# A change to a kernel

A Trainium2 kernel in Tile. Each change is traced through the code before it is run; then its result is given, and at the end why.

## The inputs

From the reference program:

~~~python
kernel_name = 'mk_recurrent_d2_jaxref_r4_4890a3'
~~~

The reference program's inputs, by name, type and shape:

~~~text
L0_attn_x: float32 [4, 1024, 512]
L0_attn_Wqkv: float32 [512, 1536]
L0_attn_bqkv: float32 [1536]
L0_attn_Wout: float32 [512, 512]
L0_attn_bout: float32 [512]
L0_attn_slopes: float32 [16]
L0_ffn_w_fc: float32 [2048, 512]
L0_ffn_w_proj: float32 [512, 2048]
L1_attn_wq: float32 [512, 512]
L1_attn_wk: float32 [512, 512]
L1_attn_wv: float32 [512, 512]
L1_attn_wo: float32 [512, 512]
L1_ffn_wq_gate: int32 [1408, 512]
L1_ffn_s_gate: float32 [1408]
L1_ffn_wq_up: int32 [1408, 512]
L1_ffn_s_up: float32 [1408]
L1_ffn_wq_down: int32 [512, 1408]
L1_ffn_s_down: float32 [512]
~~~

## The kernel

This version passes the check below. Parts that the changes do not touch are left out, as marked.

~~~python
# ... lines 1 to 4 stand in the diff
import concourse.tile as tile
from concourse import mybir
from concourse.masks import make_identity
# ... lines 8 to 13 stand in the diff
P = 128
B, N, D = 4, 1024, 512
NT = B * N
H, HD = 16, 32
KD = D // P
NTILE = NT // P
BLK = 512
TPB = BLK // P
NBLK = NT // BLK
FF0 = 2048
FF1 = 1408
NH1 = FF1 // P
QB = 128.0
QEPS = 1e-6
@with_exitstack
def kernel_body(ctx, tc, ins, out):
# ... lines 30 to 46 stand in the diff
    nc.vector.memset(ones, 1.0)
    eps5 = const.tile([P, 1], F32, tag="eps5", name="eps5")
# ... lines 49 to 54 stand in the diff
    def moments(pool, src, dst, name):
        n = src.shape[1] // 512
        bs = pool.tile([P, n, 6], F32, tag=f"bs{n}", name=f"bs_{name}")
        for c in range(n):
            nc.vector.bn_stats(bs[:, c, :], src[:, c * 512 : (c + 1) * 512])
        nc.vector.bn_aggr(dst, bs.rearrange("p c s -> p (c s)"))
    def inv_std(v, eps):
        nc.scalar.activation(v, v, AF.Sqrt, bias=eps)
        nc.vector.reciprocal(v, v)
    def transpose_to(dst, src, name, on_scalar):
        t = tr(f"tr_{name}")
        for k in range(4):
            nc.tensor.transpose(t[:, k, :], src[:, k * P : (k + 1) * P], ident)
        if on_scalar:
            nc.scalar.copy(dst, t)
        else:
            nc.vector.tensor_copy(dst, t)
    with ExitStack() as es:
        wp = es.enter_context(tc.tile_pool(name="a0w", bufs=1, reuse_waits="tile"))
        p2 = es.enter_context(tc.tile_pool(name="a0", bufs=2, reuse_waits="tile"))
        xt = {}
        def load_x(blk):
            for i in range(TPB):
                t = blk * TPB + i
                xt[t] = p2.tile([P, D], F32, tag="x", name=f"x0_{t}", bufs=6)
                nc.sync.dma_start(out=xt[t], in_=x_t[t])
        load_x(0)
        wqkv = []
        for k in range(KD):
            w = wp.tile([P, 3 * D], F32, tag=f"wqkv{k}", name=f"wqkv{k}")
            nc.sync.dma_start(out=w, in_=ins["Wqkv"][k * P : (k + 1) * P, :])
            wqkv.append(w)
        bqk = wp.tile([P, 8], F32, tag="bqk", name="bqk")
        nc.sync.dma_start(out=bqk, in_=ins["bqk"])
        vb = wp.tile([P, D], F32, tag="vb", name="vb")
        nc.sync.dma_start(out=vb, in_=ins["bv"].partition_broadcast(P))
        slb = wp.tile([P, H], F32, tag="slb", name="slb")
        nc.sync.dma_start(out=slb, in_=ins["slopes"].partition_broadcast(P))
        slp = wp.tile([P, 4], F32, tag="slp", name="slp")
        nc.sync.dma_start(out=slp, in_=ins["slopes_p"])
        bdmask = wp.tile([P, P], F32, tag="bdmask", name="bdmask")
        nc.sync.dma_start(out=bdmask, in_=ins["c_bdmask"])
        kj = wp.tile([P, 1], F32, tag="kj", name="kj")
        nc.sync.dma_start(out=kj, in_=ins["c_kj"])
        boutb = wp.tile([P, D], F32, tag="boutb", name="boutb")
        nc.sync.dma_start(out=boutb, in_=ins["bout"].partition_broadcast(P))
        wout = wp.tile([P, KD, D], F32, tag="wout", name="wout")
        nc.sync.dma_start(out=wout, in_=ins["Wout"].rearrange("(k p) n -> p k n", p=P))
        dec = wp.tile([P, H, P], F32, tag="dec", name="dec")
        qdec = wp.tile([P, 4, P], F32, tag="qdec", name="qdec")
        kdec = wp.tile([P, H], F32, tag="kdec", name="kdec")
        blkdec = wp.tile([P, 4], F32, tag="blkdec", name="blkdec")
        with tc.tile_pool(name="decw", bufs=1) as dp:
            cst = dp.tile([P, 3, P], F32, tag="cst", name="cst")
            nc.sync.dma_start(out=cst, in_=ins["c_decay"])
            nc.vector.tensor_scalar(slb, slb, -1.0, None, ALU.mult)
            nc.vector.tensor_scalar(slp, slp, -1.0, None, ALU.mult)
            for h in range(H):
                nc.scalar.activation(dec[:, h, :], cst[:, 0, :], AF.Exp, scale=slb[:, h : h + 1])
            nc.vector.tensor_tensor(
                dec, dec, cst[:, 1, None, :].to_broadcast([P, H, P]), ALU.mult
            )
            for g in range(4):
                nc.scalar.activation(qdec[:, g, :], cst[:, 2, :], AF.Exp, scale=slp[:, g : g + 1])
            nc.scalar.activation(kdec, slb, AF.Exp, scale=kj)
            nc.scalar.activation(blkdec, slp, AF.Exp, scale=float(P))
        state = [wp.tile([P, TPB + 1, P], F32, tag=f"st{g}", name=f"state{g}") for g in range(4)]
        def prep(blk):
            st = st0[blk]
            xnT = p2.tile([P, KD, BLK], F32, tag="xnT", name=f"xnT0_{blk}")
            for i in range(TPB):
                t = blk * TPB + i
                moments(p2, xt[t], st[:, i, 0:2], f"a{t}")
            inv_std(st[:, :, 1], eps5)
            for i in range(TPB):
                t = blk * TPB + i
                xn = p2.tile([P, D], F32, tag="xn", name=f"xn0_{t}")
                nc.vector.tensor_scalar(
                    xn, xt.pop(t), st[:, i, 0:1], st[:, i, 1:2], ALU.subtract, ALU.mult
                )
                moments(p2, xn, st[:, i, 2:4], f"b{t}")
                transpose_to(xnT[:, :, i * P : (i + 1) * P], xn, f"x0_{t}", True)
            inv_std(st[:, :, 3], eps6)
            return xnT
        def values(blk, xnT):
            v = p2.tile([P, TPB, D], F32, tag="v", name=f"v0_{blk}", bufs=1)
            for i in range(TPB):
                a = acc(f"v0ps_{blk}_{i}")
                for k in range(KD):
                    nc.tensor.matmul(
                        a, lhsT=xnT[:, k, i * P : (i + 1) * P], rhs=wqkv[k][:, 2 * D : 3 * D],
                        start=(k == 0), stop=(k == KD - 1),
                    )
                nc.vector.tensor_tensor(v[:, i, :], a, vb, ALU.add)
            return v
        def project(blk, g, xnT, v):
            nm = f"{blk}_{g}"
            qT = p2.tile([P, BLK], F32, tag="qT", name=f"qT0_{nm}")
            kT = p2.tile([P, BLK], F32, tag="kT", name=f"kT0_{nm}")
            for which, dst in ((1, kT), (0, qT)):
                a = acc(f"qk0_{nm}_{which}")
                c0 = which * D + g * P
                for k in range(KD):
                    nc.tensor.matmul(
                        a, lhsT=wqkv[k][:, c0 : c0 + P], rhs=xnT[:, k, :],
                        start=(k == 0), stop=(k == KD - 1),
                    )
                b0 = which * 4 + g
                nc.scalar.activation(dst, a, AF.Identity, bias=bqk[:, b0 : b0 + 1])
            qd = p2.tile([P, TPB, P], F32, tag="qd", name=f"qd0_{nm}")
            nc.gpsimd.tensor_tensor(
                qd, qT.rearrange("p (c i) -> p c i", i=P),
                qdec[:, g, None, :].to_broadcast([P, TPB, P]), ALU.mult,
            )
            kps = tr(f"k0t_{nm}")
            for i in range(TPB):
                nc.tensor.transpose(kps[:, i, :], kT[:, i * P : (i + 1) * P], ident)
            kd = p2.tile([P, TPB, P], F32, tag="kd", name=f"kd0_{nm}")
            nc.vector.tensor_tensor(
                kd.rearrange("p c (r d) -> p c r d", d=HD),
                kps.rearrange("p c (r d) -> p c r d", d=HD),
                kdec[:, None, 4 * g : 4 * g + 4, None].to_broadcast([P, TPB, 4, HD]),
                ALU.mult,
            )
            u = acc(f"u0_{nm}")
            for i in range(TPB):
# ... lines 181 to 186 left out
            if not fresh:
                nc.gpsimd.tensor_copy(s[:, 0, :], s[:, TPB, :])
            nc.vector.tensor_tensor(
                s[:, 1:, :], u.rearrange("p (c e) -> p c e", e=P),
                bdmask[:, None, :].to_broadcast([P, TPB, P]), ALU.mult,
            )
            for i in range(1 if fresh else 0, TPB):
                nc.vector.scalar_tensor_tensor(
                    s[:, i + 1, :], s[:, i, :], blkdec[:, g : g + 1], s[:, i + 1, :],
                    ALU.mult, ALU.add,
                )
            return qT, kT, qd
        def attend(blk, g, v, qT, kT, qd):
            nm = f"{blk}_{g}"
            fresh = blk % 2 == 0
            pts = []
            for pair in range(2):
                sc = big(f"sc0_{nm}_{pair}")
                for rr in range(2):
                    r0 = (2 * pair + rr) * HD
                    for i in range(TPB):
                        nc.tensor.matmul(
                            sc[:, rr, i * P : (i + 1) * P],
                            lhsT=kT[r0 : r0 + HD, i * P : (i + 1) * P],
                            rhs=qT[r0 : r0 + HD, i * P : (i + 1) * P],
                            start=True, stop=True,
                        )
                pt = p2.tile([P, 2, TPB, P], F32, tag="pt", name=f"pt0_{nm}_{pair}", bufs=3)
                h0 = 4 * g + 2 * pair
                for rr in range(2):
                    nc.vector.tensor_tensor(
                        pt[:, rr], sc[:, rr].rearrange("p (c i) -> p c i", i=P),
                        dec[:, h0 + rr, None, :].to_broadcast([P, TPB, P]), ALU.mult,
                    )
                pts.append(pt)
            o = acc(f"o0_{nm}")
            for i in range(TPB):
                cols = slice(i * P, (i + 1) * P)
                first = fresh and i == 0
                if not first:
                    nc.tensor.matmul(
                        o[:, cols], lhsT=state[g][:, i, :], rhs=qd[:, i, :], start=True, stop=False
                    )
                for r in range(4):
                    h = 4 * g + r
                    nc.tensor.matmul(
                        o[r * HD : (r + 1) * HD, cols],
                        lhsT=v[:, i, h * HD : (h + 1) * HD], rhs=pts[r // 2][:, r % 2, i, :],
                        start=first, stop=True,
                    )
            oT = p2.tile([P, BLK], F32, tag="oT", name=f"oT0_{nm}", bufs=5)
            nc.scalar.copy(oT, o)
            return oT
        def output(blk, oTs):
            for i in range(TPB):
                a = acc(f"wo0_{blk}_{i}")
# ... lines 243 to 247 left out
                nc.vector.tensor_tensor(xs[blk * TPB + i], a, boutb, ALU.add)
        xnT = prep(0)
        for blk in range(NBLK):
            if blk + 1 < NBLK:
                load_x(blk + 1)
            v = values(blk, xnT)
            nxt = project(blk, 0, xnT, v)
            oTs = []
            xnT_next = None
            for g in range(4):
                cur = nxt
                if g < 3:
                    nxt = project(blk, g + 1, xnT, v)
                elif blk + 1 < NBLK:
                    xnT_next = prep(blk + 1)
                oTs.append(attend(blk, g, v, *cur))
            output(blk, oTs)
            xnT = xnT_next
    with ExitStack() as es:
        wp = es.enter_context(tc.tile_pool(name="f0w", bufs=1, reuse_waits="tile"))
        p2 = es.enter_context(tc.tile_pool(name="f0", bufs=2, reuse_waits="tile"))
        nfc, npj = KD, FF0 // P
        wfc = [wp.tile([P, FF0], F32, tag=f"wfc{k}", name=f"wfc{k}") for k in range(nfc)]
        wpj = [wp.tile([P, 4, D], F32, tag=f"wpj{k}", name=f"wpj{k}") for k in range(npj // 4)]
# ... lines 272 to 278 left out
        def ternarize(tiles, name):
            part = wp.tile([P, 4], F32, tag=f"part_{name}", name=f"part_{name}")
            for k, w in enumerate(tiles):
                nc.vector.tensor_reduce(
                    part[:, k : k + 1], w, AX.X, ALU.add, apply_absolute_value=True
                )
            tot = acc(f"tot_{name}")
            nc.tensor.matmul(tot[:, :4], lhsT=ones, rhs=part, start=True, stop=True)
            gam = wp.tile([P, 4], F32, tag=f"gam_{name}", name=f"gam_{name}")
            nc.vector.tensor_reduce(gam[:, 0:1], tot[:, :4], AX.X, ALU.add)
            nc.vector.tensor_scalar(gam[:, 0:1], gam[:, 0:1], 1.0 / (FF0 * D), None, ALU.mult)
            nc.vector.tensor_scalar(gam[:, 1:2], gam[:, 0:1], QEPS, 0.5, ALU.add, ALU.mult)
            nc.vector.tensor_scalar(gam[:, 2:3], gam[:, 1:2], -1.0, None, ALU.mult)
            nc.vector.tensor_scalar(gam[:, 3:4], gam[:, 0:1], 1.0 / QB, None, ALU.mult)
            for k, w in enumerate(tiles):
                neg = p2.tile([P, FF0], F32, tag="h", name=f"neg_{name}_{k}", bufs=3)
                nc.vector.tensor_scalar(neg, w, gam[:, 2:3], None, ALU.is_lt)
                nc.vector.scalar_tensor_tensor(w, w, gam[:, 1:2], neg, ALU.is_gt, ALU.subtract)
            return gam[:, 3:4]
        def quantize(xv, gam):
            nc.vector.tensor_reduce(gam[:, 0:1], xv, AX.X, ALU.max, apply_absolute_value=True)
            nc.vector.reciprocal(gam[:, 1:2], gam[:, 0:1])
            nc.vector.tensor_scalar(xv, xv, gam[:, 1:2], QB, ALU.mult, ALU.mult)
            nc.vector.tensor_scalar(xv, xv, QB - QEPS, -QB + QEPS, ALU.min, ALU.max)
        x0 = {}
        def load_x0(t):
            x0[t] = p2.tile([P, D], F32, tag="x", name=f"x0f_{t}", bufs=3)
            nc.sync.dma_start(out=x0[t], in_=x_t[t])
        load_x0(0)
        g_fc = ternarize(wfc, "fc")
        g_pj = ternarize([w.rearrange("p c n -> p (c n)") for w in wpj], "pj")
        def norm_in(t):
            st = st0[t // TPB]
            i = t % TPB
            xq = p2.tile([P, D], F32, tag="xq", name=f"xq_{t}")
            nc.gpsimd.tensor_scalar(
                xq, x0[t], st[:, i, 0:1], st[:, i, 1:2], ALU.subtract, ALU.mult
            )
            nc.vector.tensor_scalar(xq, xq, st[:, i, 2:3], st[:, i, 3:4], ALU.subtract, ALU.mult)
            gam = p2.tile([P, 3], F32, tag="gam1", name=f"gam1_{t}", bufs=3)
            quantize(xq, gam)
            nc.vector.tensor_scalar(gam[:, 2:3], gam[:, 0:1], g_fc, None, ALU.mult)
            xqT = p2.tile([P, KD, P], F32, tag="xqT", name=f"xqT_{t}")
            transpose_to(xqT, xq, f"xq_{t}", True)
            return xqT, gam[:, 2:3]
        def fc(t, xqT, sc):
            h = p2.tile([P, FF0], F32, tag="h", name=f"h_{t}", bufs=3)
            for half in range(2):
                a = big(f"fc_{t}_{half}")
                for c in range(2):
                    c0 = (2 * half + c) * 512
                    for k in range(KD):
                        nc.tensor.matmul(
                            a[:, c, :], lhsT=xqT[:, k, :], rhs=wfc[k][:, c0 : c0 + 512],
                            start=(k == 0), stop=(k == KD - 1),
                        )
                nc.scalar.activation(
                    h[:, half * 1024 : (half + 1) * 1024], a.rearrange("p c n -> p (c n)"),
                    AF.Gelu, scale=sc,
                )
            mv = p2.tile([P, 2], F32, tag="mv", name=f"mv_{t}", bufs=3)
            moments(p2, h, mv, f"h{t}")
            inv_std(mv[:, 1:2], eps6)
            nc.vector.tensor_scalar(h, h, mv[:, 0:1], mv[:, 1:2], ALU.subtract, ALU.mult)
            gam = p2.tile([P, 3], F32, tag="gam2", name=f"gam2_{t}", bufs=3)
            quantize(h, gam)
            nc.vector.tensor_scalar(gam[:, 2:3], gam[:, 0:1], g_pj, 0.5, ALU.mult, ALU.mult)
            return h, gam[:, 2:3]
        def proj(t, h, hsc):
            def hT_of(q):
                hT = p2.tile([P, 4, P], F32, tag="hT", name=f"hT0_{t}_{q}", bufs=4)
                transpose_to(hT, h[:, q * 512 : (q + 1) * 512], f"h_{t}_{q}", q % 2 == 0)
                return hT
            d = acc(f"pj_{t}")
            hT = hT_of(0)
            for q in range(4):
                nxt = hT_of(q + 1) if q < 3 else None
                for c in range(4):
                    nc.tensor.matmul(
                        d, lhsT=hT[:, c, :], rhs=wpj[q][:, c, :],
                        start=(q == 0 and c == 0), stop=(q == 3 and c == 3),
                    )
                hT = nxt
            th = p2.tile([P, D], F32, tag="th", name=f"th0_{t}")
            nc.scalar.activation(th, d, AF.Tanh, scale=hsc)
# ... lines 364 to 369 stand in the diff
            if t + 1 < NTILE:
                load_x0(t + 1)
            hq = fc(t, *cur)
            if t + 1 < NTILE:
                cur = norm_in(t + 1)
            if pending is not None:
# ... lines 376 to 386 stand in the diff
            nc.sync.dma_start(out=W[n], in_=ins[n + "T"].rearrange("(k p) n -> p k n", p=P))
        rot = wp.tile([P, P], F32, tag="rot", name="rot")
# ... lines 389 to 469 stand in the diff
                        a, lhsT=yT[g, qh][:, c0 : c0 + P], rhs=W["wo"][:, g, :],
# ... lines 471 to 526 stand in the diff
        nc.sync.dma_start(out=sg, in_=ins["s_gate"])
        su = wp.tile([P, NH1], F32, tag="su", name="su")
        nc.sync.dma_start(out=su, in_=ins["s_up"])
        sdb = wp.tile([P, D], F32, tag="sdb", name="sdb")
        nc.sync.dma_start(out=sdb, in_=ins["s_down"].partition_broadcast(P))
        sg2 = wp.tile([P, NH1], F32, tag="sg2", name="sg2")
        nc.vector.tensor_scalar(sg2, sg, 0.5, None, ALU.mult)
        sgu = wp.tile([P, NH1], F32, tag="sgu", name="sgu")
        nc.vector.tensor_tensor(sgu, sg2, su, ALU.mult)
        wg, wu, wd = [], [], []
        for c in range(NH1):
            for n, lst in (("gate", wg), ("up", wu)):
                q = p2.tile([P, KD, P], I32, tag="wint", name=f"{n}_int{c}", bufs=4)
                nc.sync.dma_start(
                    out=q,
                    in_=ins[f"wq_{n}T"][:, c * P : (c + 1) * P].rearrange("(k p) n -> p k n", p=P),
                )
                w = wp.tile([P, KD, P], F32, tag=f"w{n}{c}", name=f"w{n}{c}")
                nc.vector.tensor_scalar(w, q, -128.0, None, ALU.add)
                lst.append(w)
        for c in range(NH1):
            q = p2.tile([P, D], I32, tag="wint", name=f"down_int{c}", bufs=4)
            nc.sync.dma_start(out=q, in_=ins["wq_downT"][c * P : (c + 1) * P, :])
# ... lines 550 to 563 stand in the diff
        def gated(blk, xnT):
            hs = []
            for c in range(NH1):
                gu = big(f"gu_{blk}_{c}")
                for n, w in enumerate((wg, wu)):
                    for k in range(KD):
                        nc.tensor.matmul(
                            gu[:, n, :], lhsT=w[c][:, k, :], rhs=xnT[:, k, :],
                            start=(k == 0), stop=(k == KD - 1),
                        )
                h = p2.tile([P, BLK], F32, tag="h", name=f"h1_{blk}_{c}", bufs=14)
                nc.scalar.activation(h, gu[:, 0, :], AF.Tanh, scale=sg2[:, c : c + 1])
                nc.vector.scalar_tensor_tensor(h, h, 1.0, gu[:, 0, :], ALU.add, ALU.mult)
                nc.vector.scalar_tensor_tensor(
                    h, h, sgu[:, c : c + 1], gu[:, 1, :], ALU.mult, ALU.mult
                )
                hs.append(h)
            return hs
        def down(blk, hs):
            for i in range(TPB):
                t = blk * TPB + i
                s = p2.tile([P, D], F32, tag="s", name=f"s1_{t}")
                nc.sync.dma_start(out=s, in_=s1_t[t])
                d = acc(f"dn_{t}")
                for c in range(NH1):
                    nc.tensor.matmul(
                        d, lhsT=hs[c][:, i * P : (i + 1) * P], rhs=wd[c],
                        start=(c == 0), stop=(c == NH1 - 1),
                    )
                th = p2.tile([P, D], F32, tag="th", name=f"th1_{t}")
# ... lines 594 to 600 stand in the diff
            hs = gated(blk, xnT)
            if blk + 1 < NBLK:
                xnT = prep2(blk + 1)
            down(blk, hs)
def _constants():
    f32 = np.float32
    j = np.arange(P)
    diff = j[None, :] - j[:, None]
    decay = np.stack([np.maximum(diff, 0), diff >= 0, np.broadcast_to(j, (P, P))], 1).astype(f32)
    bdmask = (j[:, None] // HD == j[None, :] // HD).astype(f32)
    kj = (P - j).astype(f32)[:, None]
    half, quarter = HD // 2, HD // 4
    rot = np.zeros((P, P), f32)
    inv = (f32(1.0) / f32(10000.0) ** (np.arange(0, HD, 2, dtype=f32) / f32(HD))).astype(f32)
    ang = np.arange(N, dtype=f32)[:, None] * inv[None, :]
    rope = np.zeros((P, 2, N), f32)
    for f in range(P):
        i = f % HD
        if i >= half:
            rope[f, 0] = 1.0
            continue
        low = i < quarter
        rot[f + quarter if low else f - quarter, f] = 1.0
        rope[f, 0] = np.cos(ang[:, i])
        rope[f, 1] = -np.sin(ang[:, i]) if low else np.sin(ang[:, i])
    return {"c_decay": decay, "c_bdmask": bdmask, "c_kj": kj, "c_rot": rot, "c_rope": rope}
def kernel(
    L0_attn_x, L0_attn_Wqkv, L0_attn_bqkv, L0_attn_Wout, L0_attn_bout, L0_attn_slopes,
    L0_ffn_w_fc, L0_ffn_w_proj, L1_attn_wq, L1_attn_wk, L1_attn_wv, L1_attn_wo,
    L1_ffn_wq_gate, L1_ffn_s_gate, L1_ffn_wq_up, L1_ffn_s_up, L1_ffn_wq_down, L1_ffn_s_down,
):
    import concourse.bacc as bacc
    from concourse.bass_utils import run_bass_kernel_spmd
    a = np.asarray
    bqkv = a(L0_attn_bqkv)
    given = {
        "x": a(L0_attn_x).reshape(NT, D),
        "Wqkv": a(L0_attn_Wqkv),
        "bqk": bqkv[: 2 * D].reshape(8, P).T,
        "bv": bqkv[2 * D :],
        "Wout": a(L0_attn_Wout),
        "bout": a(L0_attn_bout),
        "slopes": a(L0_attn_slopes),
        "slopes_p": np.repeat(a(L0_attn_slopes), HD).reshape(4, P).T,
        "w_fcT": a(L0_ffn_w_fc).T,
        "w_projT": a(L0_ffn_w_proj).T,
        "wqT": a(L1_attn_wq).T,
        "wkT": a(L1_attn_wk).T,
        "wvT": a(L1_attn_wv).T,
        "woT": a(L1_attn_wo).T,
        "wq_gateT": a(L1_ffn_wq_gate).T,
        "wq_upT": a(L1_ffn_wq_up).T,
        "wq_downT": a(L1_ffn_wq_down).T,
        "s_gate": a(L1_ffn_s_gate).reshape(NH1, P).T,
        "s_up": a(L1_ffn_s_up).reshape(NH1, P).T,
        "s_down": a(L1_ffn_s_down),
        **_constants(),
    }
    nc = bacc.Bacc("TRN2", target_bir_lowering=False, num_devices=1)
    arrays, ins = {}, {}
    for name, v in given.items():
        v = np.ascontiguousarray(v)
        arrays[f"in_{name}"] = v
        ins[name] = nc.dram_tensor(
            f"in_{name}", v.shape, mybir.dt.from_np(v.dtype), kind="ExternalInput"
        ).ap()
    out = nc.dram_tensor("out", (NT, D), F32, kind="ExternalOutput").ap()
    with tile.TileContext(nc) as tc:
        kernel_body(tc, ins, out)
    r = run_bass_kernel_spmd(nc, [arrays], core_ids=[0])
    return r.results[0]["out"].reshape(B, N, D)
~~~

## The check

Each version is built for the chip and then run in the instruction-level simulator with its race detector on. The run must end, and the outputs must be finite and agree with the reference within bounds. A version can fail by a data race, a semaphore race, a deadlock, NaN or inf, wrong values, a read of memory that it has not written, or a refusal by the build. The simulator fills memory that was never written with NaN and refuses most reads of bytes that still belong to an earlier tile. Tile gives a tile its slot at its first write; tiles of one tag take their slots in the order in which the code first writes them, while other ready work may be reordered; a deadlock over slots is found when the kernel is built.

## Change 1, to the kernel above

~~~diff
--- before.py
+++ after.py
@@ -1,4 +1,5 @@
 import math
+from collections import deque
 from contextlib import ExitStack
 import numpy as np
 import concourse.bass as bass
@@ -8,6 +9,7 @@
 from concourse._compat import with_exitstack
 F32 = mybir.dt.float32
 I32 = mybir.dt.int32
+BF16 = mybir.dt.bfloat16
 AF = mybir.ActivationFunctionType
 ALU = mybir.AluOpType
 AX = mybir.AxisListType
@@ -30,17 +32,18 @@
     nc = tc.nc
     PSUM = bass.MemoryType.PSUM
     const = ctx.enter_context(tc.tile_pool(name="const", bufs=1))
-    xs_pool = ctx.enter_context(tc.tile_pool(name="xs", bufs=1))
-    psum = ctx.enter_context(tc.tile_pool(name="psum", bufs=2, space=PSUM))
     dram = ctx.enter_context(tc.tile_pool(name="dram", bufs=1, space=bass.MemoryType.DRAM))
     x_t = ins["x"].rearrange("(t p) d -> t p d", p=P)
     out_t = out.rearrange("(t p) d -> t p d", p=P)
+    psum = None
     def big(name):
         return psum.tile([P, 2, 512], F32, tag="big", name=name)
     def acc(name):
         return psum.tile([P, 512], F32, tag="acc", name=name)
     def tr(name):
         return psum.tile([P, 4, P], F32, tag="tr", name=name)
+    x1 = dram.tile([NT, D], F32, tag="x1", name="x1")
+    x1_t = x1.rearrange("(t p) d -> t p d", p=P)
     ident = const.tile([P, P], F32, tag="ident", name="ident")
     make_identity(nc, ident)
     ones = const.tile([P, P], F32, tag="ones", name="ones")
@@ -49,6 +52,11 @@
     nc.vector.memset(eps5, 1e-5)
     eps6 = const.tile([P, 1], F32, tag="eps6", name="eps6")
     nc.vector.memset(eps6, 1e-6)
+    layer0 = ctx.enter_context(ExitStack())
+    psum = layer0.enter_context(
+        tc.tile_pool(name="psum0", bufs=2, space=PSUM, reuse_waits="tile")
+    )
+    xs_pool = layer0.enter_context(tc.tile_pool(name="xs", bufs=1, reuse_waits="tile"))
     xs = [xs_pool.tile([P, D], F32, tag=f"xs{t}", name=f"xs{t}") for t in range(NTILE)]
     st0 = [const.tile([P, TPB, 4], F32, tag=f"st0_{i}", name=f"st0_{i}") for i in range(NBLK)]
     st1 = [const.tile([P, TPB, 2], F32, tag=f"st1_{i}", name=f"st1_{i}") for i in range(NBLK)]
@@ -364,6 +372,7 @@
             nc.vector.scalar_tensor_tensor(th, th, 1.0, d, ALU.add, ALU.mult)
             nc.vector.scalar_tensor_tensor(xs[t], th, hsc, xs[t], ALU.mult, ALU.mult)
             nc.gpsimd.tensor_tensor(xs[t], xs[t], x0.pop(t), ALU.add)
+            nc.sync.dma_start(out=x1_t[t], in_=xs[t])
         cur = norm_in(0)
         pending = None
         for t in range(NTILE):
@@ -376,11 +385,17 @@
                 proj(t - 1, *pending)
             pending = hq
         proj(NTILE - 1, *pending)
+    layer0.close()
     s1 = dram.tile([NT, D], F32, tag="s1", name="s1")
     s1_t = s1.rearrange("(t p) d -> t p d", p=P)
     with ExitStack() as es:
+        pp = es.enter_context(
+            tc.tile_pool(name="psuma", bufs=1, space=PSUM, reuse_waits="tile")
+        )
         wp = es.enter_context(tc.tile_pool(name="a1w", bufs=1, reuse_waits="tile"))
         p2 = es.enter_context(tc.tile_pool(name="a1", bufs=2, reuse_waits="tile"))
+        def ring(name):
+            return pp.tile([P, 2, 512], F32, tag="ring", name=name, bufs=3)
         W = {}
         for n in ("wv", "wk", "wq", "wo"):
             W[n] = wp.tile([P, KD, D], F32, tag=n, name=n)
@@ -389,81 +404,91 @@
         nc.sync.dma_start(out=rot, in_=ins["c_rot"])
         cs = wp.tile([P, 2, N], F32, tag="cs", name="cs")
         nc.sync.dma_start(out=cs, in_=ins["c_rope"])
+        onesb = wp.tile([P, P], BF16, tag="onesb", name="onesb")
+        nc.vector.tensor_copy(onesb, ones)
+        identb = wp.tile([P, P], BF16, tag="identb", name="identb")
+        nc.vector.tensor_copy(identb, ident)
+        pieces = []
+        for i in range(2):
+            m3 = wp.tile([P, TPB, P], BF16, tag=f"m3_{i}", name=f"m3_{i}")
+            nc.vector.memset(m3, 0.0)
+            pieces.append(m3)
         TB = N // P
         QKS = 1.0 / math.sqrt(HD)
+        xnTs = {}
         def prep1(b):
             xnT = p2.tile([P, KD, N], F32, tag="xnT", name=f"xnT1_{b}", bufs=1)
+            xnTs[b] = xnT
             for half in range(2):
                 st = st1[2 * b + half]
+                xt = []
                 for i in range(TPB):
                     t = b * TB + half * TPB + i
-                    moments(p2, xs[t], st[:, i, :], f"c{t}")
+                    x = p2.tile([P, D], F32, tag="x", name=f"x1_{t}", bufs=5)
+                    nc.sync.dma_start(out=x, in_=x1_t[t])
+                    moments(p2, x, st[:, i, :], f"c{t}")
+                    xt.append(x)
                 inv_std(st[:, :, 1], eps5)
                 for i in range(TPB):
                     j = half * TPB + i
                     t = b * TB + j
                     xn = p2.tile([P, D], F32, tag="xn", name=f"xn1_{t}")
                     nc.vector.tensor_scalar(
-                        xn, xs[t], st[:, i, 0:1], st[:, i, 1:2], ALU.subtract, ALU.mult
-                    )
-                    transpose_to(xnT[:, :, j * P : (j + 1) * P], xn, f"x1_{t}", i % 2 == 0)
-            return xnT
-        def heads_in(b, g, xnT):
+                        xn, xt[i], st[:, i, 0:1], st[:, i, 1:2], ALU.subtract, ALU.mult
+                    )
+                    tp = ring(f"tr_x1_{t}")[:, 0, :].rearrange("p (k c) -> p k c", c=P)
+                    for k in range(KD):
+                        nc.tensor.transpose(tp[:, k, :], xn[:, k * P : (k + 1) * P], ident)
+                    dst = xnT[:, :, j * P : (j + 1) * P]
+                    if i % 2 == 0:
+                        nc.scalar.copy(dst, tp)
+                    else:
+                        nc.vector.tensor_copy(dst, tp)
+                    yield
+        heads = {}
+        def heads_in(b, g):
             nm = f"{b}_{g}"
-            v = p2.tile([P, TB, P], F32, tag="v", name=f"v1_{nm}")
+            xnT = xnTs[b]
+            v = p2.tile([P, TB, P], F32, tag="v", name=f"v1_{nm}", bufs=3)
+            kT = p2.tile([P, N], F32, tag="wkT", name=f"wkT1_{nm}", bufs=3)
+            qT = p2.tile([P, N], F32, tag="wqT", name=f"wqT1_{nm}", bufs=3)
+            heads[b, g] = v, kT, qT
+            for n, dst in (("wk", kT), ("wq", qT)):
+                for half in range(2):
+                    cols = slice(half * 512, (half + 1) * 512)
+                    a = ring(f"{n}1_{nm}_{half}")
+                    for k in range(KD):
+                        nc.tensor.matmul(
+                            a[:, 0, :], lhsT=W[n][:, k, g * P : (g + 1) * P], rhs=xnT[:, k, cols],
+                            start=(k == 0), stop=(k == KD - 1),
+                        )
+                    raw = p2.tile([P, 512], F32, tag="raw", name=f"raw_{n}_{nm}_{half}")
+                    nc.scalar.copy(raw, a[:, 0, :])
+                    yield
+                    ro = ring(f"rot_{n}_{nm}_{half}")[:, 0, :]
+                    nc.tensor.matmul(ro, lhsT=rot, rhs=raw, start=True, stop=True)
+                    nc.vector.tensor_tensor(dst[:, cols], ro, cs[:, 1, cols], ALU.mult)
+                    nc.vector.tensor_tensor(raw, raw, cs[:, 0, cols], ALU.mult)
+                    nc.vector.tensor_tensor(dst[:, cols], dst[:, cols], raw, ALU.add)
+            yield
             for half in range(2):
-                a = acc(f"v1ps_{nm}_{half}")
+                a = ring(f"v1ps_{nm}_{half}")
                 for i in range(TPB):
                     t0 = (half * TPB + i) * P
                     for k in range(KD):
                         nc.tensor.matmul(
-                            a[:, i * P : (i + 1) * P], lhsT=xnT[:, k, t0 : t0 + P],
+                            a[:, 0, i * P : (i + 1) * P], lhsT=xnT[:, k, t0 : t0 + P],
                             rhs=W["wv"][:, k, g * P : (g + 1) * P],
                             start=(k == 0), stop=(k == KD - 1),
                         )
                 nc.vector.tensor_copy(
-                    v[:, half * TPB : (half + 1) * TPB, :], a.rearrange("p (c e) -> p c e", e=P)
-                )
-            outs = []
-            for n in ("wk", "wq"):
-                dst = p2.tile([P, N], F32, tag=n + "T", name=f"{n}T1_{nm}")
-                for half in range(2):
-                    cols = slice(half * 512, (half + 1) * 512)
-                    a = acc(f"{n}1_{nm}_{half}")
-                    for k in range(KD):
-                        nc.tensor.matmul(
-                            a, lhsT=W[n][:, k, g * P : (g + 1) * P], rhs=xnT[:, k, cols],
-                            start=(k == 0), stop=(k == KD - 1),
-                        )
-                    raw = p2.tile([P, 512], F32, tag="raw", name=f"raw_{n}_{nm}_{half}")
-                    nc.scalar.copy(raw, a)
-                    ro = tr(f"rot_{n}_{nm}_{half}").rearrange("p a b -> p (a b)")
-                    nc.tensor.matmul(ro, lhsT=rot, rhs=raw, start=True, stop=True)
-                    nc.vector.tensor_tensor(dst[:, cols], ro, cs[:, 1, cols], ALU.mult)
-                    nc.gpsimd.tensor_tensor(raw, raw, cs[:, 0, cols], ALU.mult)
-                    nc.gpsimd.tensor_tensor(dst[:, cols], dst[:, cols], raw, ALU.add)
-                outs.append(dst)
-            return v, outs[0], outs[1]
-        def scores(nm, r, qt, kT, qT):
-            r0 = r * HD
-            sc = big(f"sc1_{nm}")
-            for n in range(2):
-                nc.tensor.matmul(
-                    sc[:, n, :], lhsT=qT[r0 : r0 + HD, qt * P : (qt + 1) * P],
-                    rhs=kT[r0 : r0 + HD, n * 512 : (n + 1) * 512], start=True, stop=True,
-                )
-            scf = sc.rearrange("p a b -> p (a b)")
-            m = p2.tile([P, 4], F32, tag="m", name=f"m_{nm}", bufs=4)
-            nc.vector.tensor_reduce(m[:, 0:1], scf, AX.X, ALU.max)
-            nc.vector.tensor_scalar(m[:, 1:2], m[:, 0:1], -QKS, None, ALU.mult)
-            p = p2.tile([P, N], F32, tag="p", name=f"p_{nm}")
-            nc.scalar.activation(p, scf, AF.Exp, bias=m[:, 1:2], scale=QKS, accum_out=m[:, 2:3])
-            nc.vector.reciprocal(m[:, 3:4], m[:, 2:3])
-            nc.vector.tensor_scalar(p, p, m[:, 3:4], None, ALU.mult)
-            return p
+                    v[:, half * TPB : (half + 1) * TPB, :],
+                    a[:, 0, :].rearrange("p (c e) -> p c e", e=P),
+                )
+                yield
         def wo_out(b, yT):
             for i in range(TB):
-                a = acc(f"wo1_{b}_{i}")
+                a = ring(f"wo1_{b}_{i}")[:, 0, :]
                 qh, c0 = i // 4, (i % 4) * P
                 for g in range(4):
                     nc.tensor.matmul(
@@ -471,56 +496,161 @@
                         start=(g == 0), stop=(g == 3),
                     )
                 so = p2.tile([P, D], F32, tag="so", name=f"so_{b}_{i}")
-                nc.vector.tensor_copy(so, a)
+                nc.scalar.copy(so, a)
                 nc.sync.dma_start(out=s1_t[b * TB + i], in_=so)
-        for b in range(B):
-            xnT = prep1(b)
-            nxt = heads_in(b, 0, xnT)
-            yT = {}
-            for g in range(4):
-                v, kT, qT = nxt
-                units = [(qh, r, qt) for qh in range(2) for r in range(4) for qt in range(4)]
-                queue = []
-                hold = {}
-                def finish(unit, p):
-                    qh, r, qt = unit
-                    nm = f"{b}_{g}_{qh}_{r}_{qt}"
-                    if qt % 2 == 0:
-                        hold["pT"] = p2.tile([P, TB, 2 * P], F32, tag="pT", name=f"pT_{nm}")
-                    pT = hold["pT"]
-                    c0 = (qt % 2) * P
-                    for half in range(2):
-                        transpose_to(
-                            pT[:, half * 4 : half * 4 + 4, c0 : c0 + P],
-                            p[:, half * 512 : (half + 1) * 512], f"p_{nm}_{half}", half == 0,
-                        )
-                    if qt % 2 == 0:
-                        return
-                    if r == 0 and qt == 1:
-                        hold["y"] = acc(f"y_{nm}")
-                    y = hold["y"]
-                    q0 = (qt // 2) * 2 * P
-                    for kb in range(TB):
-                        nc.tensor.matmul(
-                            y[r * HD : (r + 1) * HD, q0 : q0 + 2 * P],
-                            lhsT=v[:, kb, r * HD : (r + 1) * HD], rhs=pT[:, kb, :],
-                            start=(kb == 0), stop=(kb == TB - 1),
-                        )
-                    if r == 3 and qt == 3:
-                        yT[g, qh] = p2.tile([P, 512], F32, tag=f"yT{g}{qh}", name=f"yT_{nm}", bufs=1)
-                        nc.scalar.copy(yT[g, qh], y)
-                for n, unit in enumerate(units):
-                    qh, r, qt = unit
-                    p = scores(f"{b}_{g}_{qh}_{r}_{qt}", r, qh * 4 + qt, kT, qT)
-                    queue.append((unit, p))
-                    if len(queue) > 1:
-                        finish(*queue.pop(0))
-                    if n == 16 and g < 3:
-                        nxt = heads_in(b, g + 1, xnT)
-                while queue:
-                    finish(*queue.pop(0))
-            wo_out(b, yT)
+                yield
+        filler = deque()
+        def fill(n):
+            while n and filler:
+                if next(filler[0], filler) is filler:
+                    filler.popleft()
+                else:
+                    n -= 1
+        def finish(gen):
+            while gen in filler:
+                fill(1)
+        def top(u, j, hp, mx):
+            b, g, qh = u
+            _, kT, qT = heads[b, g]
+            qt, n = j // 2, j % 2
+            sc = ring(f"sq_{b}_{g}_{qh}_{j}_{hp}")
+            q0 = qh * 512 + qt * P
+            for hh in range(2):
+                r = slice((2 * hp + hh) * HD, (2 * hp + hh + 1) * HD)
+                nc.tensor.matmul(
+                    sc[:, hh, :], lhsT=qT[r, q0 : q0 + P], rhs=kT[r, n * 512 : (n + 1) * 512],
+                    start=True, stop=True,
+                )
+            nc.vector.tensor_reduce(mx[:, qt, 2 * hp : 2 * hp + 2, n], sc, AX.X, ALU.max)
+        def split(s, u, mx):
+            nm = p2.tile([P, TPB, 4], F32, tag="nm", name=f"nm_{s}")
+            nc.vector.tensor_reduce(nm, mx, AX.X, ALU.max, negate=True)
+            m3 = pieces[s % 2].rearrange("p q (h c) -> p q h c", c=HD)
+            nc.vector.tensor_copy(m3[:, :, :, 0], nm)
+            nc.vector.tensor_tensor(nm, nm, m3[:, :, :, 0], ALU.subtract)
+            nc.vector.tensor_copy(m3[:, :, :, 1], nm)
+            nc.vector.tensor_tensor(nm, nm, m3[:, :, :, 1], ALU.subtract)
+            nc.vector.tensor_copy(m3[:, :, :, 2], nm)
+        def turn(s):
+            tp = pp.tile([P, TPB, P], BF16, tag="ring", name=f"tr_m_{s}", bufs=3)
+            for i in range(TPB):
+                nc.tensor.transpose(tp[:, i, :], pieces[s % 2][:, i, :], identb)
+            mT = p2.tile([P, TPB * P], BF16, tag="mT", name=f"mT_{s}")
+            nc.scalar.copy(mT, tp.rearrange("p q c -> p (q c)"))
+            return mT
+        def expo(u, kb, hp, mT, pT):
+            b, g, qh = u
+            _, kT, qT = heads[b, g]
+            sc = ring(f"sk_{b}_{g}_{qh}_{kb}_{hp}")
+            rows = [(2 * hp + hh) * HD for hh in range(2)]
+            for hh, r0 in enumerate(rows):
+                nc.tensor.matmul(
+                    sc[:, hh, :], lhsT=kT[r0 : r0 + HD, kb * P : (kb + 1) * P],
+                    rhs=qT[r0 : r0 + HD, qh * 512 : (qh + 1) * 512], start=True, stop=False,
+                )
+            for hh, r0 in enumerate(rows):
+                nc.tensor.matmul(
+                    sc[:, hh, :], lhsT=onesb[r0 : r0 + 3, :], rhs=mT[r0 : r0 + 3, :],
+                    start=False, stop=True,
+                )
+            nc.scalar.activation(pT[:, 2 * hp : 2 * hp + 2, :], sc, AF.Exp, scale=QKS)
+        def values1(u, kb, pT, y):
+            v = heads[u[0], u[1]][0]
+            for h in range(4):
+                r = slice(h * HD, (h + 1) * HD)
+                nc.tensor.matmul(
+                    y[r, :], lhsT=v[:, kb, r], rhs=pT[:, h, :],
+                    start=(kb == 0), stop=(kb == TB - 1),
+                )
+        def sums(z, parts):
+            for n, part in enumerate(parts):
+                for h in range(4):
+                    nc.tensor.matmul(
+                        z[h * HD : (h + 1) * HD, :], lhsT=ones[:, :HD], rhs=part[:, h, :],
+                        start=(n == 0), stop=(n == len(parts) - 1),
+                    )
+        units = [(b, g, qh) for b in range(B) for g in range(4) for qh in range(2)]
+        yTs = {b: {} for b in range(B)}
+        filler.append(prep1(0))
+        filler.append(heads_in(0, 0))
+        fill(1000)
+        mT = None
+        late = None
+        fed = None
+        for s in range(len(units) + 1):
+            new = units[s] if s < len(units) else None
+            old = units[s - 1] if s else None
+            if new and new[2] == 0:
+                if fed is not None:
+                    finish(fed)
+                n = s // 2 + 1
+                if n < 4 * B:
+                    b, g = divmod(n, 4)
+                    if g == 0:
+                        filler.append(prep1(b))
+                    fed = heads_in(b, g)
+                    filler.append(fed)
+            mx = p2.tile([P, TPB, 4, 2], F32, tag="mx", name=f"mx_{s}") if new else None
+            y = pp.tile([P, 512], F32, tag="y", name=f"y_{s}") if old else None
+            held, parts = None, []
+            for j in range(TB + 1):
+                if j < TB:
+                    pT = None
+                    if old:
+                        pT = p2.tile([P, 4, 512], F32, tag="pT", name=f"pT_{s}_{j}", bufs=4)
+                    for hp in range(2):
+                        if new:
+                            top(new, j, hp, mx)
+                        if old:
+                            expo(old, j, 1 - hp, mT, pT)
+                if old and j:
+                    values1(old, j - 1, held, y)
+                if j == TB and new:
+                    split(s, new, mx)
+                if old and j < TB:
+                    if j % 4 == 1:
+                        part = p2.tile([P, 4, 512], F32, tag="part", name=f"part_{s}_{j}", bufs=3)
+                        nc.gpsimd.tensor_tensor(part, held, pT, ALU.add)
+                        parts.append(part)
+                    elif j % 4:
+                        nc.gpsimd.tensor_tensor(parts[-1], parts[-1], pT, ALU.add)
+                    held = pT
+                if late and j == 3:
+                    u, yr, ps = late
+                    z = pp.tile([P, 512], F32, tag="z", name=f"z_{s}")
+                    sums(z, ps)
+                    rz = p2.tile([P, 512], F32, tag="rz", name=f"rz_{s}")
+                    nc.vector.reciprocal(rz, z)
+                    b, g, qh = u
+                    yT = p2.tile([P, 512], F32, tag=f"yT{g}{qh}", name=f"yT_{b}_{g}_{qh}", bufs=1)
+                    nc.vector.tensor_tensor(yT, yr, rz, ALU.mult)
+                    yTs[b][g, qh] = yT
+                    if g == 3 and qh == 1:
+                        filler.appendleft(wo_out(b, yTs[b]))
+                    late = None
+                if j in (0, 2, 4, 5, 7, 8):
+                    fill(2)
+            if old:
+                yr = p2.tile([P, 512], F32, tag="yr", name=f"yr_{s}")
+                nc.scalar.copy(yr, y)
+                late = old, yr, parts
+            if new:
+                mT = turn(s)
+        u, yr, ps = late
+        z = pp.tile([P, 512], F32, tag="z", name="z_last")
+        sums(z, ps)
+        rz = p2.tile([P, 512], F32, tag="rz", name="rz_last")
+        nc.vector.reciprocal(rz, z)
+        b, g, qh = u
+        yT = p2.tile([P, 512], F32, tag=f"yT{g}{qh}", name=f"yT_{b}_{g}_{qh}", bufs=1)
+        nc.vector.tensor_tensor(yT, yr, rz, ALU.mult)
+        yTs[b][g, qh] = yT
+        filler.append(wo_out(b, yTs[b]))
+        fill(1000)
     with ExitStack() as es:
+        psum = es.enter_context(
+            tc.tile_pool(name="psum1", bufs=2, space=PSUM, reuse_waits="tile")
+        )
         wp = es.enter_context(tc.tile_pool(name="f1w", bufs=1, reuse_waits="tile"))
         p2 = es.enter_context(tc.tile_pool(name="f1", bufs=2, reuse_waits="tile"))
         sg = wp.tile([P, NH1], F32, tag="sg", name="sg")
@@ -550,14 +680,19 @@
             w = wp.tile([P, D], F32, tag=f"wd{c}", name=f"wd{c}")
             nc.vector.scalar_tensor_tensor(w, q, -128.0, sdb, ALU.add, ALU.mult)
             wd.append(w)
+        x2 = {}
         def prep2(blk):
             st = st1[blk]
+            for i in range(TPB):
+                t = blk * TPB + i
+                x2[t] = p2.tile([P, D], F32, tag="x", name=f"x2_{t}", bufs=8)
+                nc.sync.dma_start(out=x2[t], in_=x1_t[t])
             xnT = p2.tile([P, KD, BLK], F32, tag="xnT", name=f"xnT2_{blk}")
             for i in range(TPB):
                 t = blk * TPB + i
                 xn = p2.tile([P, D], F32, tag="xn", name=f"xn2_{t}")
                 nc.gpsimd.tensor_scalar(
-                    xn, xs[t], st[:, i, 0:1], st[:, i, 1:2], ALU.subtract, ALU.mult
+                    xn, x2[t], st[:, i, 0:1], st[:, i, 1:2], ALU.subtract, ALU.mult
                 )
                 transpose_to(xnT[:, :, i * P : (i + 1) * P], xn, f"x2_{t}", True)
             return xnT
@@ -594,7 +729,7 @@
                 nc.scalar.activation(th, d, AF.Tanh, scale=0.5)
                 nc.vector.scalar_tensor_tensor(th, th, 1.0, d, ALU.add, ALU.mult)
                 nc.vector.scalar_tensor_tensor(th, th, 0.5, s, ALU.mult, ALU.mult)
-                nc.gpsimd.tensor_tensor(th, th, xs[t], ALU.add)
+                nc.gpsimd.tensor_tensor(th, th, x2.pop(t), ALU.add)
                 nc.sync.dma_start(out=out_t[t], in_=th)
         xnT = prep2(0)
         for blk in range(NBLK):
~~~

### Trace

1. Hunks in order.
   - Imports: `deque` and `BF16`.
   - Pools: `psum` becomes `psum0` and, with `xs`, goes into `layer0`. DRAM tile `x1` is added.
   - Layer 0 tail: each `xs[t]` is stored to `x1_t[t]`, then `layer0.close()`.
   - Attention pool: PSUM `psuma` with tag `ring` (3), `y` and `z` (1 each).
   - Attention constants: `onesb`, `identb` and two zeroed `m3` tiles, all bf16.
   - `prep1`, `heads_in` and `wo_out` become generators; `v`, `wkT` and `wqT` get 3 slots.
   - Softmax is rewritten as `top`, `split`, `turn`, `expo`, `values1` and `sums`, with a new driver loop.
   - Last layer: `psum1`, and `x2` tiles (tag `x`, 8 slots) reloaded from `x1`.

2. PSUM count. `psum0`: big 2×2, acc 2, tr 2, which is 8 banks. `psuma`: ring 3×2, y 1, z 1, which is 8. `psum1` is 8 again. Each is closed before the next opens: `layer0.close()` stands before `psuma`, and the attention `ExitStack` ends before `psum1`. `big`, `acc` and `tr` read the enclosing `psum`, which is rebound, and no attention code calls them. Fits.

3. SBUF in attention, bytes per partition.
   - Weights: 32768+512+8192+256+256+2048 = 44032.
   - Work: xnT 16384, x 10240, xn 4096, v/kT/qT 36864, raw 4096, so 4096, mT 2048, pT 32768, part 24576, yr 4096, rz 4096, yT 16384. That is 159744, plus about 450 of small tiles.
   - Constants: about 1800.
   - Total is near 206050 against the Trainium skill's about 208 KiB usable, about 6.8 KB spare. It depends on `xs` being gone, and `layer0.close()` removes it.

4. Who writes `x1` before it is read? `nc.sync.dma_start(out=x1_t[t], in_=xs[t])` runs in `proj` for every t, the last through `proj(NTILE - 1, ...)`. The Trainium skill warns that two DMAs through the same queue are not ordered, so queue order alone would not do. `x1` is a tile from the `dram` pool, so its accesses are tracked, and the read waits for the store's completion.

5. Generator protocol. `next(filler[0], filler) is filler` is true only on exhaustion, then `popleft`. A yield gives None and costs one. `heads_in` yields 4+1+2 = 7, `prep1` 8, `wo_out` 8. At s=0, `fill(1000)` has already produced `heads[0,0]`, and `fed` is head 1. At s=2 `finish(fed)` drains it before `heads[0,1]` is used. At s=6, n=4 gives b=1, g=0: `prep1(1)` is queued ahead of `heads_in(1,0)`, so `xnTs[1]` exists at its first line. At s=62, n=32 is not below 16, so nothing is queued; in fact the queueing ends after s=28, with 32 units. The last `new` is s=31 and the loop ends at s=32, so 62 is no trip at all.

6. Can `xnT` with one slot deadlock, its next first write coming ahead of a reader in the code? `prep1(1)` starts after `finish(fed)` has emitted `heads_in(0,3)`, the last reader. Closed by that call.

7. Three head slots. At s=2k the new head is k, old is k-1, fed is k+1. The fed slot belonged to head k-2, last used as old at s=2k-2. The late stage uses only `yr` and `ps`. Safe at s=4: heads 1, 2, 3 live, head 0 done at s=2.

8. `yT{g}{qh}`, one slot. For batch 0, `wo_out` is pushed left at s=9, j=3. In that s the calls at j=4, 5, 7, 8 give 8 yields: all eight tiles are emitted. `yT00` of batch 1 is written at s=10, j=3, after them. No wait on a reader that comes later in the code. No ring tile is held across a yield and `wo_out` does not use `raw`.

9. Ring, `pT` and `part` slots: a deadlock? Each ring tile is read right after its matmuls. `pT` j needs slot j-4, whose readers (`values1` and the gpsimd add) come by iteration j-3. `part`: two from s-1 live, `part_{s,1}` takes the third, `sums` frees the old two at j=3, `part_{s,5}` follows at j=5. `y` is first written at j=1 after the previous `nc.scalar.copy(yr, y)`. No cycle.

10. Do parts cover all keys? j=1 adds 0+1, j=2, 3 accumulate, j=4 only sets `held`, j=5 adds 4+5, j=6, 7 accumulate. `values1` runs for j-1 = 0..7, the last at j=8 with `held` being tile 7. Complete.

11. Maximum path. `top` with j=5 gives qt=2, n=1, writing `mx[:, 2, 2hp:2hp+2, 1]`; all 4×4×2 entries are filled before `split` at j=8. `negate=True` gives minus the maximum. Pieces go to columns h*32+0, 1, 2; transposed, they are rows r0..r0+2, just `mT[r0 : r0 + 3, :]`, columns i*128+query. `onesb` of ones adds their sum to each key row, and three bf16 pieces rebuild the fp32 value closely. The exponent is QKS(score − max), then at most about zero. Unused columns were zeroed by `memset`.

12. PSUM bits and row tiles. The skill says different row tiles may not write one bank at once. In `expo` and `top`, each `hh` has its own bank of the two, and the follow-up K=3 matmul sits on the same r0 row tile as the K=32 one. `start=True` there clears only its bank. In `values1` and `sums`, heads write different quadrants of a bank, and the zero region is per quadrant, so four open groups do not clear each other.

13. Operand legality. bf16 transposes write a bf16 tile with bf16 identity, in even unit-step runs, as the skill requires; ScalarE reads them. GpSimd touches only `part` and `pT`, in SBUF. Vector inputs take at most one PSUM operand (`ro` with `cs`). `z` is read by `reciprocal` alone.

14. `x2`: 8 slots. `prep2(1)` precedes `down(0)`, so 4+4 live; `prep2(2)` follows `down(0)`, which pops four. `st1` was filled by `moments` for all eight blocks in `prep1`. Exact fit, no cycle.

15. Forecast. No fault stands. The riskiest new access is the bf16 max correction accumulating into the fp32 score bank; per-`hh` banks, the shared r0 tile and the zeroed `m3` close it. Remaining risk is the tight SBUF total. A pass is expected.

Verdict before the run: it passes the check (chance of passing: 83 in 100).

### Result

The version passed the check.

## Why change 1 passed

A near version deadlocked:

~~~text
DeadlockException: Deadlock detected!
Tile xn1_10_9016 (needed by I-9017, InstTensorScalarPtr from kernel.py::436) is waiting for a slot of tag 'xn' of pool 'a1' (bufs=2); all of that tag's slots are held by xn1_8_8947, xn1_9_8955.
Tile x1_15_9111 (needed by I-9112, InstDMACopy from kernel.py::428) is waiting for a slot of tag 'x' of pool 'a1' (bufs=5); all of that tag's slots are held by x1_10_8935, x1_11_8940, x1_12_9096, x1_13_9101, x1_14_9106.
Tile wkT1_0_2_7795 (needed by I-7806, InstTensorTensor from kernel.py::470) is waiting for a slot of tag 'wkT' of pool 'a1' (bufs=2); all of that tag's slots are held by wkT1_0_0_7293, wkT1_0_1_7389.
[cut]
~~~

From that version to this one:

~~~diff
--- before.py
+++ after.py
@@ -450,7 +450,7 @@
             nm = f"{b}_{g}"
             xnT = xnTs[b]
-            v = p2.tile([P, TB, P], F32, tag="v", name=f"v1_{nm}")
-            kT = p2.tile([P, N], F32, tag="wkT", name=f"wkT1_{nm}")
-            qT = p2.tile([P, N], F32, tag="wqT", name=f"wqT1_{nm}")
+            v = p2.tile([P, TB, P], F32, tag="v", name=f"v1_{nm}", bufs=3)
+            kT = p2.tile([P, N], F32, tag="wkT", name=f"wkT1_{nm}", bufs=3)
+            qT = p2.tile([P, N], F32, tag="wqT", name=f"wqT1_{nm}", bufs=3)
             heads[b, g] = v, kT, qT
             for n, dst in (("wk", kT), ("wq", qT)):
~~~

The slot order of the head tiles is where this could most easily have broken. At s=2k, `new` is head k, `old` is head k-1 and `fed` is `heads_in` for head k+1. Head k-1 is read by `expo` and `values1` through the rest of that s, while `if j in (0, 2, 4, 5, 7, 8):` already runs `fill(2)`. Three heads therefore live at once.

At s=2 the call at j=0 emits head 2's first write of `dst[:, cols]`, before `expo` of (0,0,1) for kb=1 to 7. With two slots that write needs head 0's slot, which those later `expo` calls still read.

The near version's message says this directly: wkT1_0_2 waits for tag 'wkT' (bufs=2), held by wkT1_0_0 and wkT1_0_1. The write waits on readers that come later in the code. Likely the waiting multiply keeps its `ro` ring bank, so the work behind it stalls, and the `xn` and `x` waits are consequences; the message is cut and does not show that link.

`bufs=3` on `v`, `wkT` and `wqT` closes it: head k+1 takes the slot of head k-2, last read at s=2k-2. The message shows the slots held, and the stated check says that a tile gets its slot at its first write; a tile's release depends on all its accessors.

The trace in hindsight. The forecast was right. Step 7 decided it: "The fed slot belonged to head k-2, last used as old at s=2k-2" is the fact that two slots would violate, and its count for s=4 (heads 1, 2, 3) recounts correctly.

Step 13 is false in "GpSimd touches only `part` and `pT`": the changed `prep2` and `down` lines also give it `x2`, with `xn`, `st` and `th`. All of these are SBUF, so the conclusion stands. Step 5's "At s=62" is no trip, as that step itself says; the last queueing is at s=28 with n=15.

The result settles the doubt over the SBUF total and over slot cycles in this build. The chip's PSUM behaviour is not run.

To carry over. When a software pipeline prefetches the next tile while the current and previous ones are still read, count the tiles of that tag alive at the prefetch's first write, in code order, against `bufs`.
